# A change to a kernel

A Trainium2 kernel in raw Bass. Each change is traced through the code before it is run; then its result is given, and at the end why.

## The inputs

The reference program's inputs, by name, type and shape:

~~~text
x: float32 [12500, 256]
src: int32 [200000]
dst: int32 [200000]
edge_weight: float32 [200000]
L0_gnn_W1: float32 [256, 256]
L0_gnn_b1: float32 [256]
L0_gnn_W2: float32 [256, 256]
L0_gnn_b2: float32 [256]
L0_ffn_router_w: float32 [8, 256]
L0_ffn_w1: float32 [8, 256, 256]
L0_ffn_b1: float32 [8, 256]
L0_ffn_w2: float32 [8, 256, 256]
L0_ffn_b2: float32 [8, 256]
~~~

## The kernel

This version passes the check below. Parts that the changes do not touch are left out, as marked.

~~~python
from contextlib import ExitStack
import concourse.bass as bass
from concourse import mybir
F32 = mybir.dt.float32
I32 = mybir.dt.int32
U32 = mybir.dt.uint32
ALU = mybir.AluOpType
ACT = mybir.ActivationFunctionType
AX = mybir.AxisListType
P = 128
N, D, NEDGE, NEXP = 12500, 256, 200000, 8
KD = D // P
NB = -(-N // P)
NP = NB * P
LAST = N - (NB - 1) * P
GE = 512
GT = GE // P
R = 4
MR = 5
NI = 98
NG = NI * R
NT = NG * GT
LO, HI = 16, 6
W = LO * HI
GQ = 98
# ... lines 26 to 29 left out
PAD = P
DUMMY = PAD + NP
ACCW = DUMMY + P
DTOP, DNONE = NB + 1, NB
# ... lines 34 to 38 left out
YS = 14
SG = 8
QG = 4
ST = SG * GT
NS = NG // SG
SB = 10
# ... lines 45 to 51 stand in the diff
        return ctx.enter_context(nc.sbuf_tensor(name, shape, dt))
    def pb(name):
        return ctx.enter_context(nc.psum_tensor(name, [P, 512], F32))
    def sem(name):
        return ctx.enter_context(nc.semaphore(name))
# ... lines 57 to 67 stand in the diff
        return wbuf[0:GQ, n * GW:(n + 1) * GW].rearrange("q (c e) -> q c e", c=GC)
    dst_f, src_f, ew_g, rel_g = (edges_at(n) for n in range(4))
    dst_i, src_i = dst_f.bitcast(I32), src_f.bitcast(I32)
    at = [0]
    def behind(words, parts=P):
        v = wbuf[0:parts, at[0]:at[0] + words]
        at[0] += words
        return v
# ... lines 76 to 80 left out
    at[0] = 3 * GW
    winT = behind(GC * W, GQ)
    degT = behind(P, NB)
    mean2, dif, sq = behind(NB), behind(NB), behind(NB)
# ... lines 85 to 90 stand in the diff
    at2 = [0]
    def tile(words):
        v = work[:, at2[0]:at2[0] + words]
        at2[0] += words
        return v
    x2, tok, free, lin = tile(D), tile(D), tile(D), tile(D)
    tokS = [tile(KD * P).rearrange("p (k n) -> p k n", k=KD) for u in range(2)]
    front = [tile(D) for u in range(2)]
# ... lines 99 to 112 stand in the diff
    relT = sb("relT", [P, NT])
    ewT = sb("ewT", [P, NT])
    msg = sb("msg", [P, MR * GT, D])
    sel = sb("sel", [P, R * GT, W])
# ... lines 117 to 129 left out
    xrel = sb("xrel", [P, GT])
    ident = sb("ident", [P, P])
    iota = sb("iota", [P, P])
# ... lines 133 to 135 left out
    gbase = sb("gbase", [GQ, GC])
    gextra = sb("gextra", [GQ, GC])
    gcol = sb("gcol", [GQ, GC])
# ... lines 139 to 145 stand in the diff
    rwT = sb("rwT", [P, KD, NEXP])
    b1_s = sb("b1_s", [P, NEXP, KD])
# ... lines 148 to 157 stand in the diff
    halfi = sb("halfi", [P, 1], I32)
    rs = sb("rs", [P, 1])
# ... lines 160 to 170 left out
    part = [pb(f"part{i}") for i in range(2)]
    psG, psT = pb("psG"), pb("psT")
    psH = [pb(f"psH{i}") for i in range(2)]
    psY = [pb(f"psY{i}") for i in range(2)]
# ... lines 175 to 181 stand in the diff
    ps_tab, ps_h1, ps_y2 = psG[:, D:2 * D], psT[:, 0:D], psT[:, D:2 * D]
    ps_tok, ps_lg = psT[:, 0:D], psT[:, D:D + NEXP]
    held = {e: sem(f"held_{n}") for e, n in ((nc.vector, "dve"), (nc.scalar, "act"), (nc.tensor, "pe"), (nc.sync, "sp"), (nc.gpsimd, "pool"))}
    def hold(eng):
        eng.sem_inc(held[eng], 1)
# ... lines 187 to 192 left out
    s_const = sem("s_const")
    s_spare = sem("s_spare")
    s_wts = sem("s_wts")
    s_experts = sem("s_experts")
    s_chain = sem("s_chain")
# ... lines 198 to 201 left out
    s_edgeC = sem("s_edgeC")
# ... lines 203 to 226 left out
    s_rwt = sem("s_rwt")
    s_x = [sem(f"s_xin{j}") for j in range(NB // XS)]
    s_std = sem("s_std")
# ... lines 230 to 235 stand in the diff
    s_y1out = [sem(f"s_y1out{i}") for i in range(YS)]
    s_msg = [sem(f"s_msg{r}") for r in range(MR)]
    s_sel = sem("s_sel")
    s_part = sem("s_part")
    s_added = sem("s_added")
    s_xfree = [sem(f"s_xfree{l}") for l in range(2)]
    s_xidx = [sem(f"s_xidx{l}") for l in range(2)]
    s_xmsg = [sem(f"s_xmsg{l}") for l in range(2)]
    s_xsel = [sem(f"s_xsel{l}") for l in range(2)]
    s_xpart = [sem(f"s_xpart{l}") for l in range(2)]
# ... lines 246 to 255 left out
    s_y2C = sem("s_y2C")
    s_y2out = sem("s_y2out")
# ... lines 258 to 276 left out
    block = ctx.enter_context(nc.Block())
    def words(eng, ap, n, low, high, why="they were worked out of node numbers below N, within these bounds"):
        _, v = nc.values_load_multi_w_load_instructions(ap, engines=[eng.engine], min_val=low, max_val=high,
                                                        skip_runtime_bounds_check_because=why)
# ... lines 281 to 288 stand in the diff
        return words(eng, tslot[0:1, t, k - 1:k], 1, low, high)[0]
    class Slot:
        def __init__(self, k, u, pair=None, col=None, entry=None, row=None):
            self.k, self.u, self.pair = k, u, (k + u) // 2 if pair is None else pair
            self.col, self.entry, self.row = col, entry, row
    def late(eng, l, body):
        def places(n):
            if isinstance(n, int) and n == 0 and l == 1:
# ... lines 297 to 307 stand in the diff
        elif count > 0:
            eng.wait_ge(s, count)
    def stand(eng, slot):
# ... lines 311 to 317 left out
    def _(sp):
        sp.wait_ge(s_pads, 1)
        for dram, tile, landed in ((dst, dst_i, s_dst), (ew, ew_g, s_ew), (src, src_i, s_src)):
            sp.dma_start(tile[:, 0:FULLC, :], dram[0:FULLC * GQ * GE].rearrange("(c q e) -> q c e", q=GQ, e=GE)).then_inc(landed, 16)
            tail = dram[FULLC * GQ * GE:FULLC * GQ * GE + RESTQ * GE]
            sp.dma_start(tile[0:RESTQ, FULLC, :], tail.rearrange("(q e) -> q e", e=GE)).then_inc(landed, 16)
# ... lines 324 to 331 left out
        def further(l):
            with sp.Fori(0, NG) as g:
                sp.wait_ge(s_xfree[l], g + 1)
                hold(sp)
                sp.dma_start(xidx[:, :], srcT[:, bass.ds(g * GT, GT)]).then_inc(s_xidx[l], 16)
        def store_y2(s):
            sp.wait_ge(s_y2, s.k)
            wait(sp, s_y2out, s.k * 16 - 16)
            stand(sp, s)
            sp.dma_start(ytab[1][bass.ds(s.col - PAD, P), :], yS[s.u][:, :]).then_inc(s_y2out, 16)
        def load_x2(s):
            wait(sp, s_x2, s.k - 2)
            stand(sp, s)
            sp.dma_start(xS[s.u][:, :], x[bass.ds(s.row, P), :]).then_inc(s_xl[s.u], 16)
        def store_out(s):
            sp.wait_ge(s_yadd, s.k * NEXP)
            wait(sp, s_out, s.k * 16 - 16)
            stand(sp, s)
            sp.dma_start(out[bass.ds(s.row, P), :], res[s.u][:, :]).then_inc(s_out, 16)
# ... lines 351 to 366 stand in the diff
                slots[k] = Slot(k, k % 2, row=slot_word(sp, ROW, k))
                load_x2(slots[k])
            if k > 2:
                store_out(slots.pop(k - 2))
        with sp.If(general(sp) > 0):
            further(1)
            late(sp, 1, both)
            sp.wait_ge(s_out, (NI + NB) * 16)
        sp.wait_ge(s_out, NI * 16)
    @block.gpsimd
    def _(pool):
        pool.memset(ident[:, :], 0.0).then_inc(s_const, 1)
        pool.iota(iota[:, :], [[1, P]], base=0, channel_multiplier=0, allow_small_or_imprecise_dtypes=True).then_inc(s_const, 1)
# ... lines 380 to 385 stand in the diff
            pool.wait_ge(s_edgeC, 2 * (((t + 1) * ST - 1) // (GQ * GT)) + 2)
            pool.tensor_tensor(whi[:, h, :, :], whi[:, h, :, :], ewT[:, t * ST:(t + 1) * ST].unsqueeze(2).broadcast_to([P, ST, HI]),
                               ALU.mult).then_inc(s_whi, 1)
            if 2 * SB <= t < 2 * SB + GC:
# ... lines 390 to 395 stand in the diff
                for h in range(2):
                    pool.wait_ge(s_hieq, j * 2 + h + 1)
                    hold(pool)
# ... lines 399 to 401 left out
        for l in range(2):
            if l == 0:
                for k in range(YS):
# ... lines 405 to 420 stand in the diff
                    for j in range(GT):
# ... lines 422 to 428 stand in the diff
        for n, (a, c) in enumerate(turns):
            tile = (relT, ewT, srcT, dstT)[a]
            act.wait_ge(s_edgeT, n + 1)
            act.activation(tile[:, c * GQ * GT:(c + 1) * GQ * GT].rearrange("p (q j) -> p j q", j=GT),
                           (psH[n % 2])[:, 0:GT * GQ].rearrange("p (j q) -> p j q", j=GT), ACT.Copy).then_inc(s_edgeC, 1)
        act.wait_ge(s_gout, 3)
        with nc.allow_non_contiguous_dma(reason="784 words, once"):
            for n, t in enumerate((gmax, gbase, gextra)):
                act.dma_start(gtab[n, :].rearrange("(c q) -> q c", q=GQ), t[:, :]).then_inc(s_grow, 16)
        for l, (w, b) in enumerate(((gw1, gb1), (gw2, gb2))):
            act.dma_start(gw[l][:, :, :], w.rearrange("(k p) n -> p k n", p=P)).then_inc(s_wts, 16)
            act.dma_start(gb[l][:, :], b.rearrange("(o n) -> o n", o=1).broadcast_to([P, D])).then_inc(s_wts, 16)
# ... lines 441 to 443 left out
        act.dma_start(rows, gtab.rearrange("(o t) g -> o t g", o=1)).then_inc(s_gready, 16)
# ... lines 445 to 481 left out
        act.activation(cols[:, 0:OH], cbanks[0][0:W, 0:OH], ACT.Copy).then_inc(s_colsA, 1)
# ... lines 483 to 490 left out
        with nc.allow_non_contiguous_dma(reason="256 words, once"):
            act.dma_start(dtab.rearrange("b p -> p b"), dinv[:, NB - 2:NB]).then_inc(s_dtab, 16)
# ... lines 493 to 500 stand in the diff
                wait(act, s_y2C, s.k - 2)
            stand(act, s)
            act.activation(aggS[:, :, :], accT[:, :, bass.ds(s.col, P)], ACT.Copy).then_inc(s_agg[l], 1)
        def hidden1(s):
            act.wait_ge(s_h1T, s.k)
            wait(act, s_tab, s.k - 1)
            stand(act, s)
            act.activation(h1T[:, :, :], ps_h1.rearrange("p (k n) -> p k n", k=KD), ACT.Copy).then_inc(s_h1C, 1)
        def table2(s):
            act.wait_ge(s_tab, s.k)
            wait(act, s_y2out, (s.k - 2) * 16)
            wait(act, s_y2T, s.k - 2)
            stand(act, s)
            act.activation(yS[s.u][:, :], ps_tab, ACT.Copy).then_inc(s_y2, 1)
        def back(s, taken):
            act.wait_ge(s_y2T, s.k)
            act.wait_ge(s_agg[0], taken)
            stand(act, s)
            act.activation(accT[:, :, bass.ds(s.col, P)], ps_y2.rearrange("p (k n) -> p k n", k=KD), ACT.Copy).then_inc(s_y2C, 1)
# ... lines 520 to 530 left out
        def gelu(s, e):
            act.wait_ge(s_h, (s.k - 1) * NEXP + e + 1)
            wait(act, s_y, (s.k - 1) * NEXP + e - 1)
# ... lines 534 to 546 left out
            for e in range(NEXP):
                gelu(s, e)
# ... lines 549 to 568 stand in the diff
        for k in range(1, NI + 2):
            s = Slot(k, k % 2, col=slot_word(act, C2, k)) if k <= NI else None
            if last:
# ... lines 572 to 578 stand in the diff
                    gelu(last, e)
            if s:
# ... lines 581 to 590 left out
    def _(pe):
        pe.sem_inc(s_degmm, 2)
        pe.wait_ge(s_const, 3)
# ... lines 594 to 615 left out
        def node_columns(c):
            pe.wait_ge(s_winC, c + 1)
            pe.wait_ge(s_onehot, c + 1)
            for u in range(2):
                to = min(OC, (u + 1) * OH)
# ... lines 621 to 625 left out
        for t in range(NS):
# ... lines 627 to 629 left out
            for u in range(SG // QG):
                at_col = (t % SB * (SG // QG) + u) * QG * HI
                for k in range(GT):
                    lo4, hi4 = u * QG * GT + k * QG, slice(u * QG * GT + k, (u + 1) * QG * GT, GT)
                    m = pe.matmul(wbanks[t // SB][0:QG * LO, at_col:at_col + QG * HI],
# ... lines 635 to 640 stand in the diff
                pe.wait_ge(s_wts, 6 * 16)
                for k in range(KD):
                    pe.transpose(psT[:, k * NEXP:(k + 1) * NEXP], rw_s[:, k * P:(k + 1) * P], ident[0:NEXP, 0:NEXP])
                pe.transpose(psT[:, 32:32 + NEXP * KD], b1_r, ident[0:NEXP * KD, 0:NEXP * KD]).then_inc(s_rwt, 1)
# ... lines 645 to 649 left out
        pe.wait_ge(s_rwt, 3)
# ... lines 651 to 683 left out
        def sums(l, s):
# ... lines 685 to 741 left out
        def project(s, e):
            pe.wait_ge(s_gelu, (s.k - 1) * NEXP + e + 1)
            wait(pe, s_yadd, (s.k - 1) * NEXP + e - 1)
# ... lines 745 to 748 left out
        def products(slot, tile0, sel0):
            for h in range(KD):
                for j in range(GT):
                    m = pe.matmul(slot[:, h * W:(h + 1) * W], msg[:, tile0 + j, h * P:(h + 1) * P], sel[:, sel0 + j, :],
# ... lines 753 to 761 stand in the diff
            if l == 1:
# ... lines 763 to 777 stand in the diff
            turn_h1(s)
            table2(s)
            turn_y2(s)
        def late1(s):
# ... lines 782 to 784 left out
            for e in range(NEXP):
                hidden(s, e)
# ... lines 787 to 805 stand in the diff
        turn_y2(s)
# ... lines 807 to 820 stand in the diff
                group(1, R * i)
            if last:
# ... lines 823 to 858 left out
    def _(v):
        n_chain = [0]
        def link(ins):
            n_chain[0] += 1
            ins.then_inc(s_chain, 1)
            v.wait_ge(s_chain, n_chain[0])
        v.memset(dst_i[:, FULLC, :], N - 1)
        v.memset(src_i[:, FULLC, :], 0)
        v.memset(ew_g[:, FULLC, :], 0.0)
        v.memset(xblock(NB - 1), 0.0)
# ... lines 869 to 875 stand in the diff
        v.wait_ge(s_dst, 48)
        link(v.tensor_copy(dst_f, dst_i))
# ... lines 878 to 882 left out
        for c in range(GC):
            v.tensor_scalar(rel_g[:, c, :], dst_f[:, c, :], gbase[:, c:c + 1], None, ALU.subtract).then_inc(s_rel, 1)
        v.wait_ge(s_src, 48)
        v.tensor_copy(src_f, src_i).then_inc(s_srcf, 1)
        def digits(numbers, low, tiles=slice(0, NT), by_number=False):
            link(v.tensor_copy(hi_i[:, tiles], numbers[:, tiles]))
            to, frm = lo_i[:, tiles], hi_i[:, tiles]
            if by_number:
                to = to.rearrange("p (s k r) -> p s k r", k=GT, r=QG)
# ... lines 892 to 899 left out
        def ends():
# ... lines 901 to 910 left out
            v.sem_inc(s_gout, 3)
        def tables():
            v.wait_ge(s_gready, 16)
# ... lines 914 to 947 stand in the diff
        def statistics(i):
            v.wait_ge(s_x[2 * i // XS], XS * 16)
# ... lines 950 to 952 left out
        for t in range(NS):
            h = t % 2
            if (t + 1) * ST > have:
                v.wait_ge(s_edgeC, 2 * chunks + 1)
# ... lines 957 to 960 left out
            wait(v, s_wmm, t - 1)
# ... lines 962 to 969 left out
            if 3 * SB <= t < 3 * SB + GC:
                c = t - 3 * SB
                v.wait_ge(s_iota, c + 1)
                v.tensor_scalar(onehot[0:GQ, c, :], onehot[0:GQ, c, :], gcol[:, c:c + 1], None, ALU.is_equal).then_inc(s_onehot, 1)
# ... lines 974 to 985 left out
        v.wait_ge(s_square, NH)
        v.tensor_scalar(mean2[:, 1:NB:2], minus_mean, -2.0, None, ALU.mult)
# ... lines 988 to 998 stand in the diff
        with v.If(general(v) > 0):
            links_before = n_chain[0]
            digits(dstT, P.bit_length() - 1)
            v.sem_inc(s_digits, 1)
# ... lines 1003 to 1008 left out
        with v.Else():
            v.sem_inc(s_chain, n_chain[0] - links_before)
        link(v.tensor_scalar(degT, degs, 1.0, None, ALU.add))
        v.sem_inc(s_degT, 1)
# ... lines 1013 to 1018 left out
        v.sem_inc(s_dinv, 1)
        link(v.tensor_tensor(lnsc_f, lnscale, dinv[:, 0:NB], ALU.mult))
        link(v.scalar_tensor_tensor(lnbi_f, mean2, -0.5, lnsc_f, ALU.mult, ALU.mult))
        v.sem_inc(s_y1C, XS)
        for b in range(NB):
            wait(v, s_y1out[b % YS], b // YS * 16)
            wait(v, s_y1T, b - YS + 1)
# ... lines 1026 to 1032 stand in the diff
                                    ewT[:, g * GT + j:g * GT + j + 1], ALU.is_equal, ALU.mult)
            t.then_inc(s_sel, 1)
        def add(q, base):
# ... lines 1036 to 1067 stand in the diff
            def __init__(self, s):
                self.s, self.at, self.n = s, (s.k - 1) * CH, 0
            def __call__(self, ins):
                self.n += 1
                ins.then_inc(s_ln, 1)
                v.wait_ge(s_ln, self.at + self.n)
                stand(v, self.s)
            def end(self):
                assert self.n < CH
                v.sem_inc(s_ln, CH - self.n)
        def linear(l, s):
            v.wait_ge(s_lin[l], s.k)
            stand(v, s)
            v.scalar_tensor_tensor((lin, x2)[l][:, :], ps_lin, dinv[:, bass.ds(s.entry, 1)], gb[l][:, :], ALU.mult, ALU.add)\
                .then_inc(s_linD[l], 1)
        def hidden1(s):
            v.wait_ge(s_linD[0], s.k)
            wait(v, s_h1T, s.k - 1)
            stand(v, s)
            v.tensor_scalar(h1[:, :], lin[:, :], 0.0, dinv[:, bass.ds(s.entry, 1)], ALU.max, ALU.mult).then_inc(s_h1, 1)
# ... lines 1088 to 1168 left out
                share(s, e, NEXP)
        v.wait_ge(s_wts, 6 * 16)
# ... lines 1171 to 1208 stand in the diff
                    v.wait_ge(s_b2, NEXP * 16)
                for e in range(4):
# ... lines 1211 to 1260 left out
def kernel(**inputs):
# ... lines 1262 to 1266 left out
    for name in _INS:
        a = np.ascontiguousarray(inputs[name])
        arrays[f"in_{name}"] = a
        args.append(nc.dram_tensor(f"in_{name}", a.shape, mybir.dt.from_np(a.dtype), kind="ExternalInput").ap())
# ... lines 1271 to 1274 left out
~~~

## The check

Each version is built for the chip and then run in the instruction-level simulator with its race detector on. The run must end, and the outputs must be finite and agree with the reference within bounds. A version can fail by a data race, a semaphore race, a deadlock, NaN or inf, wrong values, a read of memory that it has not written, or a refusal by the build. The simulator fills memory that was never written with NaN and refuses most reads of bytes that still belong to an earlier tile.

## Change 1, to the kernel above

~~~diff
--- before.py
+++ after.py
@@ -45,7 +45,35 @@
 LOW = (W - LO) // LO
 OC = NP // LO + LOW
 OH = -(-OC // 2)
+DENSE = (27,)
+PH = len(DENSE)
+GD = sum(DENSE)
+ND = GD * GT
+FIRST = [sum(DENSE[:p]) for p in range(PH + 1)]
+WT = 4
+DW = 65
+KW = WT * NB
+TB = 6
+PER = [R - 1] * GD + [R] * (NI - GD)
+CUM = [sum(PER[:i]) for i in range(NI + 1)]
+NG1 = CUM[NI]
+NS1 = 98
+NSL = max(NS1, NI)
+RATE = 3
+assert NG1 == NG - GD and GD < NI and ND <= D and KW <= 512 and NS1 >= NI and GD <= GQ
 assert NB % 2 == 0 and NG * GE >= NEDGE and FULLC == GC - 1 and R * GT == 16 and NI == NB == YS * (NI // YS) == 2 * NS and NG == NS * SG == GQ * QG and QG == GC
+def dense_places():
+    tile_at, block_at, sum_at, n = [], [], [], R
+    for groups in DENSE:
+        tile_at += range(n, n + groups * GT)
+        n += groups * GT + 1
+        block_at += [n + b // RATE for b in range(NB)]
+        n = block_at[-1] + 1
+        sum_at.append(n)
+        n += 3
+    return tile_at, block_at, sum_at
+TILE_AT, BLOCK_AT, SUM_AT = dense_places()
+assert SUM_AT[-1] < NG1 - R
 def build(nc, x, src, dst, ew, gw1, gb1, gw2, gb2, rw, ew1, eb1, ew2, eb2, out):
     ctx = ExitStack()
     def sb(name, shape, dt=F32):
@@ -57,11 +85,12 @@
     ytab = [nc.dram_tensor(f"ytab{l}", [NP + l * P, D], F32).ap() for l in range(2)]
     gtab = nc.dram_tensor("gtab", [3, NG], F32).ap()
     dtab = nc.dram_tensor("dtab", [2, P], F32).ap()
+    ptab = nc.dram_tensor("ptab", [1, 1], F32).ap()
     accbuf = sb("accbuf", [P, KD * ACCW])
     accT = accbuf[:, :].rearrange("p (k n) -> p k n", k=KD)
-    spare = [accbuf[0:1, 0:P], accbuf[0:1, PAD + NP:PAD + NP + 2 * P], accbuf[0:1, KD * ACCW - P:KD * ACCW]]
-    ready, valid = spare[0][:, 0:NI], spare[2][:, 0:NI]
-    cmax, cmax_i = spare[1][:, 0:NI], spare[1][:, P:P + NI].bitcast(I32)
+    first_edge, final_edge = accT[:, 0, 0:PAD], accT[:, 1, 0:PAD]
+    valid = accbuf[0:1, PAD + NP:PAD + NP + 2 * P][:, 0:2 * NSL].rearrange("o (l s) -> o l s", l=2)
+    small = accbuf[0:1, KD * ACCW - P:KD * ACCW]
     wbuf = sb("wbuf", [P, 2 * NEXP * KD * D])
     GW = GC * GE
     def edges_at(n):
@@ -85,6 +114,12 @@
     lnscale, lnbias, lnsc_f, lnbi_f = behind(NB), behind(NB), dif, sq
     zeros = behind(3 * W)
     assert at[0] <= 4 * GW and GC * OC <= GC * 2 * OH
+    mat = wbuf[:, 0:(DW + WT - 1) * NB]
+    at[0] = (DW + WT - 1) * NB
+    key_s = [behind(KW) for u in range(2)]
+    low_s = [behind(P) for u in range(2)]
+    iota_k = behind(KW)
+    assert at[0] <= 4 * GW
     w1_s = wbuf[:, 0:NEXP * KD * D].rearrange("p (e k n) -> p e k n", e=NEXP, k=KD)
     w2_s = wbuf[:, NEXP * KD * D:].rearrange("p (e k n) -> p e k n", e=NEXP, k=KD)
     work = sb("work", [P, 11 * D])
@@ -99,14 +134,17 @@
     hS = tile(2 * KD * P).rearrange("p (u k n) -> p u k n", u=2, k=KD)
     aggS = tile(KD * P).rearrange("p (k n) -> p k n", k=KD)
     assert at2[0] == 11 * D
+    hS2 = work[:, 8 * D:10 * D]
+    rows_in = [front[0], front[1], hS2[:, 0:D], hS2[:, D:2 * D], x2, work[:, 5 * D:6 * D]]
+    assert len(rows_in) == TB
     at2[0] = 0
     def row(words):
         return tile(words)[0:1, :]
     rows = row(3 * NG).rearrange("o (t g) -> o t g", t=3)
     ones_row = row(NG)
     xcum = row(NG + 1)
-    taken = row(NI + 1)
-    slotf = row(5 * NI).rearrange("o (t s) -> o t s", t=5)
+    taken = row(2 * (NSL + 1)).rearrange("o (l s) -> o l s", l=2)
+    slotf = row(5 * NSL).rearrange("o (t s) -> o t s", t=5)
     plain = row(1)
     assert at2[0] <= 11 * D
     srcT = sb("srcT", [P, NT], I32)
@@ -139,7 +177,10 @@
     tbase = sb("tbase", [1, NG], I32)
     textra = sb("textra", [1, NG + 1], I32)
     tgeneral = sb("tgeneral", [1, 1], I32)
-    tslot = sb("tslot", [1, 5, NI], I32)
+    tslot = sb("tslot", [1, 5, NSL], I32)
+    tmat = sb("tmat", [1, ND], I32)
+    tcol = sb("tcol", [1, PH], I32)
+    is_plain = sb("is_plain", [P, 1])
     dinv = sb("dinv", [P, NB + 2])
     gw = [sb(f"gw{l}", [P, KD, D]) for l in range(2)]
     gb = [sb(f"gb{l}", [P, D]) for l in range(2)]
@@ -148,10 +189,12 @@
     b2_s = [*(gw[l][:, k, :] for l in range(2) for k in range(KD)), gb[0], lin, free, sb("b2_last", [P, D])]
     xS = [sb(f"xS{u}", [P, D]) for u in range(2)]
     yS = xS
+    past = xS[0][:, 0:ND]
     unread = [t.rearrange("p (k n) -> p k n", k=KD) for t in (xS[1][:, :], b2_s[-1][:, :])]
     h1, h1T = tok, tokS[0]
     res = [sb(f"res{u}", [P, D]) for u in range(2)]
     rw_s, b1_r = res[0][0:NEXP, :], res[1][0:NEXP * KD, 0:P]
+    low_t, key_t = res[0][:, 0:ND], res[1][:, 0:ND]
     st1 = sb("st1", [P, 6])
     mv1 = sb("mv1", [P, 2])
     var1 = sb("var1", [P, 1])
@@ -175,7 +218,8 @@
     y1banks = [*part, psG, *psH, *psY]
     wbanks, cbanks = [*part, psG, *psY], part
     degs, degsT = psT[0:NB, LOW * LO:LOW * LO + P], psT[:, 3 * W:3 * W + NB]
-    wide = [*part, *psH, *psY]
+    wide = [*part, *psH]
+    ps_first, ps_final = psT[:, 64:64 + ND], psT[:, D:D + ND]
     def sums_of(l, n):
         return wide[n % len(wide)] if l == 0 else part[n % 2]
     ps_lin = psG[:, 0:D]
@@ -230,6 +274,17 @@
     s_var = sem("s_var")
     s_dinv = sem("s_dinv")
     s_dtab = sem("s_dtab")
+    s_edges = sem("s_edges")
+    s_ends = sem("s_ends")
+    s_past = sem("s_past")
+    s_iotak = sem("s_iotak")
+    s_plain = sem("s_plain")
+    s_hot = sem("s_hot")
+    s_outer = sem("s_outer")
+    s_mat = sem("s_mat")
+    s_rowsin = [sem(f"s_rowsin{r}") for r in range(TB)]
+    s_block = sem("s_block")
+    s_dense = sem("s_dense")
     s_y1 = sem("s_y1")
     s_y1T = sem("s_y1T")
     s_y1C = sem("s_y1C")
@@ -281,8 +336,8 @@
         return v[0:n]
     def general(eng):
         return words(eng, tgeneral[0:1, 0:1], 1, 0, 1)[0]
-    def bases_at(eng, at_row):
-        return words(eng, tbase[0:1, bass.ds(at_row * R, R)], R, PAD - (W - LO), DUMMY - LO)
+    def bases_at(eng, group, n):
+        return words(eng, tbase[0:1, group:group + n], n, PAD - (W - LO), DUMMY - LO)
     C1, E1, C2, E2, ROW = range(5)
     def slot_word(eng, t, k):
         low, high = {C1: (PAD, DUMMY), E1: (0, NB + 1), C2: (PAD, DUMMY), E2: (0, NB + 1), ROW: (0, N - P)}[t]
@@ -297,11 +352,12 @@
                 return dict(col=PAD + N - P, entry=DTOP, row=N - P)
             c = n * -P + (NB - 1) * P
             return dict(col=c + PAD, entry=n * -1 + (NB - 1), row=c)
+        slots = (NS1, NI)[l]
         for n in range(2):
-            body(Slot(NI + 1 + n, (NI + 1 + n) % 2, **places(n)))
+            body(Slot(slots + 1 + n, (slots + 1 + n) % 2, **places(n)))
         with eng.Fori(1, NB // 2) as j:
             for u in range(2):
-                body(Slot(j * 2 + (NI + 1 + u), (NI + 1 + u) % 2, pair=j + (NI // 2 + 1), **places(j * 2 + u)))
+                body(Slot(j * 2 + (slots + 1 + u), (slots + 1 + u) % 2, pair=j + (NI // 2 + 1), **places(j * 2 + u)))
     def wait(eng, s, count):
         if not isinstance(count, int):
             eng.wait_ge(s, count)
@@ -351,16 +407,29 @@
         def both(s):
             load_x2(s)
             store_out(s)
+        def load_rows(j):
+            wait(sp, s_block, j - TB + 1)
+            b = j % NB
+            sp.dma_start(rows_in[j % TB], ytab[0][b * P:(b + 1) * P, :]).then_inc(s_rowsin[j % TB], 16)
         sp.wait_ge(s_tables, 2)
-        for k in range(1, NI + 1):
+        sp.dma_start(ptab, plain).then_inc(s_plain, 16)
+        sp.wait_ge(s_plain, 16)
+        sp.dma_start(is_plain[:, :], ptab.broadcast_to([P, 1])).then_inc(s_plain, 16)
+        for k in range(YS):
+            sp.wait_ge(s_y1out[k], NB // YS * 16)
+        for k in range(1, NS1 + 1):
+            if k < NI:
+                for j, n in enumerate(BLOCK_AT):
+                    if CUM[k] <= n < CUM[k + 1]:
+                        load_rows(j)
             store_y2(Slot(k, k % 2, col=slot_word(sp, C1, k)))
         with sp.If(general(sp) > 0):
             further(0)
             late(sp, 0, store_y2)
-            sp.wait_ge(s_y2out, (NI + NB) * 16)
-            sp.wait_ge(s_y2C, NI + NB)
-        sp.wait_ge(s_y2out, NI * 16)
-        sp.wait_ge(s_y2C, NI)
+            sp.wait_ge(s_y2out, (NS1 + NB) * 16)
+            sp.wait_ge(s_y2C, NS1 + NB)
+        sp.wait_ge(s_y2out, NS1 * 16)
+        sp.wait_ge(s_y2C, NS1)
         slots = {}
         for k in range(1, NI + 3):
             if k <= NI:
@@ -380,6 +449,9 @@
         pool.wait_ge(s_const, 2)
         pool.affine_select(out=ident[:, :], in_=ident[:, :], compare_op=ALU.not_equal, fill=1.0, base=0,
                            pattern=[[-1, P]], channel_multiplier=1).then_inc(s_const, 1)
+        pool.wait_ge(s_const, 3)
+        pool.tensor_copy(first_edge, ident[:, 0:1].broadcast_to([P, P])).then_inc(s_edges, 1)
+        pool.tensor_copy(final_edge, ident[:, P - 1:P].broadcast_to([P, P])).then_inc(s_edges, 1)
         for t in range(NS):
             h = t % 2
             pool.wait_ge(s_wheq, t + 1)
@@ -390,6 +462,7 @@
                 pool.wait_ge(s_edgeC, NTR)
                 pool.iota(onehot[:, t - 2 * SB, :], [[1, OC]], base=0, channel_multiplier=0,
                           allow_small_or_imprecise_dtypes=True).then_inc(s_iota, 1)
+        pool.iota(iota_k, [[1, KW]], base=0, channel_multiplier=0, allow_small_or_imprecise_dtypes=True).then_inc(s_iotak, 1)
         pool.wait_ge(s_tables, 1)
         with pool.If(general(pool) > 0):
             with pool.Fori(0, NT // (2 * DT)) as j:
@@ -405,16 +478,16 @@
                     pool.wait_ge(s_y1out[k], NB // YS * 16)
                 pool.wait_ge(s_y1T, NB)
             else:
-                pool.wait_ge(s_y2out, NI * 16)
-            for n in range(NG):
-                q, g = l * NG + n, NG - 1 - n
+                pool.wait_ge(s_y2out, NS1 * 16)
+            for n in range((NG1, NG)[l]):
+                q, g = l * NG1 + n, NG - 1 - n
                 r = q % MR
                 wait(pool, s_part, q - MR + 1)
                 for j in range(GT):
                     pool.indirect_dma_start(msg[:, r * GT + j, :], None, ytab[l], bass.IndirectOffsetOnAxis(
                         ap=srcT[:, g * GT + j:g * GT + j + 1].bitcast(U32), axis=0)).then_inc(s_msg[r], 16)
             with pool.If(general(pool) > 0):
-                pool.wait_ge(s_part, (l + 1) * NG)
+                pool.wait_ge(s_part, NG1 + l * NG)
                 with pool.Fori(0, NG) as g:
                     pool.wait_ge(s_xidx[l], g * 16 + 16)
                     hold(pool)
@@ -422,7 +495,7 @@
                         pool.indirect_dma_start(msg[:, j, :], None, ytab[l], bass.IndirectOffsetOnAxis(
                             ap=xidx[:, j:j + 1].bitcast(U32), axis=0)).then_inc(s_xmsg[l], 16)
                 if l == 0:
-                    pool.wait_ge(s_y2out, (NI + NB) * 16)
+                    pool.wait_ge(s_y2out, (NS1 + NB) * 16)
     @block.scalar
     def _(act):
         act.preload_act_table(ACT.Square)
@@ -493,8 +566,6 @@
         act.wait_ge(s_dtab, 16)
         top_rows = dtab.rearrange("b p -> (b p)")[LAST:LAST + P].rearrange("(p o) -> p o", o=1)
         act.dma_start(dinv[:, DTOP:DTOP + 1], top_rows).then_inc(s_dtab, 16)
-        act.dma_start(w1_s, ew1.rearrange("e (k p) n -> p e k n", p=P)).then_inc(s_experts, 16)
-        act.dma_start(w2_s, ew2.rearrange("e (k p) n -> p e k n", p=P)).then_inc(s_experts, 16)
         def sums(l, s):
             wait(act, s_lin[l], s.k - 1)
             if l == 0:
@@ -549,20 +620,24 @@
         act.wait_ge(s_tables, 2)
         act.wait_ge(s_spare, 16)
         s = None
-        for k in range(1, NI + 2):
-            last, s = s, Slot(k, k % 2, col=slot_word(act, C1, k)) if k <= NI else None
+        for k in range(1, NS1 + 2):
+            last, s = s, Slot(k, k % 2, col=slot_word(act, C1, k)) if k <= NS1 else None
             if last:
                 hidden1(last)
                 table2(last)
-            if s:
-                act.wait_ge(s_added, k * R)
+            if k == NI:
+                act.wait_ge(s_dense, PH)
+                act.dma_start(w1_s, ew1.rearrange("e (k p) n -> p e k n", p=P)).then_inc(s_experts, 16)
+                act.dma_start(w2_s, ew2.rearrange("e (k p) n -> p e k n", p=P)).then_inc(s_experts, 16)
+            if s:
+                act.wait_ge(s_added, CUM[min(k, NI)])
                 sums(0, s)
             if last:
-                back(last, min(k, NI))
+                back(last, min(k, NS1))
         with act.If(general(act) > 0):
             act.wait_ge(s_xdone[0], 1)
             late(act, 0, late0)
-        act.wait_ge(s_y2C, NI)
+        act.wait_ge(s_y2C, NS1)
         for e in range(NEXP):
             act.dma_start(b2_s[e][:, :], eb2[e:e + 1, :].broadcast_to([P, D])).then_inc(s_b2, 16)
         last = None
@@ -572,7 +647,7 @@
                 gelu(last, 0)
                 gelu(last, 1)
             if s:
-                act.wait_ge(s_added, NG + k * R)
+                act.wait_ge(s_added, NG1 + k * R)
                 sums(1, s)
             if last:
                 for e in range(2, NEXP - 1):
@@ -635,6 +710,11 @@
                                   wlo[:, h, lo4:lo4 + QG, :].rearrange("p r n -> p (r n)"), whi[:, h, hi4, :],
                                   start=(k == 0), stop=(k == GT - 1))
             m.then_inc(s_wmm, 1)
+            if t == SB:
+                pe.wait_ge(s_edges, 2)
+                pe.wait_ge(s_edgeC, 1)
+                pe.matmul(ps_first, first_edge, relT[:, 0:ND], start=True, stop=True)
+                pe.matmul(ps_final, final_edge, relT[:, 0:ND], start=True, stop=True).then_inc(s_ends, 1)
             if t + 2 < NTR:
                 turn(t + 2)
             if t == 3 * SB:
@@ -753,9 +833,10 @@
                                   start=(j == 0), stop=(j == GT - 1))
             return m
         def group(l, n):
-            q, r = l * NG + n, n % R
+            q = l * NG1 + n
+            r = q % R
             m = q % MR
-            if l == 0 and n % 2 == 0:
+            if l == 0 and n % 2 == 0 and n + 1 < NG1:
                 pe.wait_ge(s_msg[(q + 1) % MR], ((q + 1) // MR + 1) * (16 * GT))
             pe.wait_ge(s_msg[m], (q // MR + 1) * (16 * GT))
             pe.wait_ge(s_sel, q + 1)
@@ -763,15 +844,25 @@
                 pe.wait_ge(s_added, q - 1)
             products(sums_of(l, n), m * GT, r * GT).then_inc(s_part, 1)
         def further(l):
-            with pe.Fori(0, NG) as g:
+            def windows(x0, x1):
+                with pe.Fori(x0, x1) as n:
+                    pe.wait_ge(s_xsel[l], n + 1)
+                    hold(pe)
+                    products(part[0], 0, 0).then_inc(s_xpart[l], 1)
+            whole = GD if l == 0 else 0
+            if whole:
+                with pe.Fori(0, whole) as g:
+                    x0, x1 = words(pe, textra[0:1, bass.ds(g, 2)], 2, 0, NG * (NP // W + 1), why=None)
+                    pe.wait_ge(s_xmsg[l], g * (16 * GT) + 16 * GT)
+                    hold(pe)
+                    windows(x0 + g, x1 + g + 1)
+                    hold(pe)
+            with pe.Fori(whole, NG) as g:
                 x0, x1 = words(pe, textra[0:1, bass.ds(g, 2)], 2, 0, NG * (NP // W + 1), why=None)
                 pe.wait_ge(s_xmsg[l], g * (16 * GT) + 16 * GT)
                 hold(pe)
                 with pe.If(x1 > x0):
-                    with pe.Fori(x0, x1) as n:
-                        pe.wait_ge(s_xsel[l], n + 1)
-                        hold(pe)
-                        products(part[0], 0, 0).then_inc(s_xpart[l], 1)
+                    windows(x0 + whole, x1 + whole)
                 hold(pe)
         def late0(s):
             sums(0, s)
@@ -787,19 +878,40 @@
                 if e:
                     project(s, e - 1)
             project(s, NEXP - 1)
+        def outer(b):
+            pe.wait_ge(s_hot, b + 1)
+            wait(pe, s_mat, b - 1)
+            pe.matmul(psY[b % 2][:, 0:KW], low_s[b % 2], key_s[b % 2], start=True, stop=True).then_inc(s_outer, 1)
+        def dense(j):
+            p, b = divmod(j, NB)
+            if b == 0:
+                pe.wait_ge(s_mat, FIRST[p + 1] * GT)
+            pe.wait_ge(s_rowsin[j % TB], (j // TB + 1) * 16)
+            for k in range(KD):
+                m = pe.matmul(psY[k][:, 0:DW], rows_in[j % TB][:, k * P:(k + 1) * P], mat[:, b:b + (DW - 1) * NB + 1:NB],
+                              start=b == 0, stop=b == NB - 1)
+            m.then_inc(s_block, 1)
+        def group1(n):
+            group(0, n)
+            for b, at_n in enumerate(TILE_AT):
+                if at_n == n:
+                    outer(b)
+            for j, at_n in enumerate(BLOCK_AT):
+                if at_n == n:
+                    dense(j)
         s = None
-        for i in range(NI + 1):
+        for i in range(NS1 + 1):
             last, s = s, Slot(i, i % 2) if i else None
             if i < NI:
-                group(0, R * i)
-                group(0, R * i + 1)
+                group1(CUM[i])
+                group1(CUM[i] + 1)
             if s:
                 sums(0, s)
             if last:
                 turn_y2(last)
             if i < NI:
-                group(0, R * i + 2)
-                group(0, R * i + 3)
+                for n in range(CUM[i] + 2, CUM[i + 1]):
+                    group1(n)
             if s:
                 turn_h1(s)
                 table2(s)
@@ -807,14 +919,15 @@
         with pe.If(general(pe) > 0):
             further(0)
             late(pe, 0, late0)
-            pe.wait_ge(s_y2C, NI + NB)
-        pe.wait_ge(s_y2C, NI)
-        pe.wait_ge(s_experts, 32)
+            pe.wait_ge(s_y2C, NS1 + NB)
+        pe.wait_ge(s_y2C, NS1)
         last = None
         for i in range(NI + 2):
             s = Slot(i, i % 2) if 0 < i <= NI else None
             g = i < NI
             if last:
+                if last.k == 1:
+                    pe.wait_ge(s_experts, 32)
                 hidden(last, 0)
                 hidden(last, 1)
             if g:
@@ -869,7 +982,7 @@
         v.memset(xS[0][:, :], 0.0).then_inc(s_pads, 1)
         v.memset(ones_row, 1.0)
         v.memset(dinv[:, NB:NB + 2], 0.0)
-        v.memset(taken[0:1, 0:1], 0.0)
+        v.memset(taken[0:1, :, 0:1], 0.0)
         v.memset(xcum[0:1, 0:1], 0.0)
         for l in range(2):
             v.sem_inc(s_xfree[l], 1)
@@ -914,34 +1027,65 @@
             link(v.tensor_tensor_scan(xcum[0:1, 1:NG + 1], ones_row[0:1, :], rows[0:1, 2, :], 0.0, ALU.mult, ALU.add))
             link(v.tensor_copy(textra[:, :], xcum[:, :]))
             link(v.tensor_scalar(tbase[:, :], rows[0:1, 1, :], float(PAD), None, ALU.add))
-            link(v.tensor_reduce(ready[0:1, :], rows[0:1, 0, :].rearrange("o (i r) -> o i r", r=R), axis=AX.X, op=ALU.max))
-            link(v.tensor_tensor_scan(cmax[0:1, :], ones_row[0:1, 0:NI], ready[0:1, :], 0.0, ALU.mult, ALU.max))
-            link(v.tensor_copy(cmax_i, cmax))
-            link(v.tensor_scalar(cmax_i, cmax_i, P.bit_length() - 1, None, ALU.arith_shift_right))
-            link(v.tensor_copy(cmax, cmax_i))
-            v.memset(ready[0:1, NI - 1:NI], float(NB))
-            link(v.tensor_scalar(ready[0:1, 0:NI - 1], cmax[0:1, NI - 2::-1], -1.0, float(NB - 1), ALU.mult, ALU.add))
-            link(v.tensor_tensor_scan(taken[0:1, 1:NI + 1], ones_row[0:1, 0:NI], ready[0:1, :], 0.0, ALU.add, ALU.min))
+            v.wait_ge(s_ends, 1)
+            v.wait_ge(s_rwt, 3)
+            v.wait_ge(s_spare, 16)
+            v.tensor_tensor(past, relT[:, 0:ND], ps_first, ALU.subtract).then_inc(s_past, 1)
+            d0 = rows[0:1, 2, 0:ND]
+            link(v.tensor_tensor(d0.rearrange("o (g j) -> o g j", j=GT), relT[0:1, 0:ND].rearrange("o (g j) -> o g j", j=GT),
+                                 rows[0:1, 1, 0:GD].unsqueeze(2).broadcast_to([1, GD, GT]), ALU.add))
+            begins, fits = small[:, 0:PH], small[:, PH:2 * PH + 1]
+            for p in range(PH):
+                v.tensor_copy(begins[:, p:p + 1], d0[:, FIRST[p] * GT:FIRST[p] * GT + 1])
+            link(v.tensor_tensor(rows[0:1, 1, 0:ND], ps_final[0:1, :], relT[0:1, 0:ND], ALU.subtract))
+            link(v.tensor_reduce(fits[:, PH:PH + 1], rows[0:1, 1, 0:ND], axis=AX.X, op=ALU.max))
+            link(v.tensor_scalar(fits[:, PH:PH + 1], fits[:, PH:PH + 1], float(WT - 1), None, ALU.is_le))
+            for p in range(PH):
+                tiles = slice(FIRST[p] * GT, FIRST[p + 1] * GT)
+                v.tensor_scalar(d0[:, tiles], d0[:, tiles], begins[:, p:p + 1], 0.0, ALU.subtract, ALU.max)
+                link(v.tensor_tensor(fits[:, p:p + 1], rows[0:1, 0, FIRST[p + 1] - 1:FIRST[p + 1]], begins[:, p:p + 1], ALU.subtract))
+            link(v.tensor_scalar(fits[:, 0:PH], fits[:, 0:PH], float(DW - 1), None, ALU.is_le))
+            link(v.tensor_scalar(tmat[:, :], d0, float(DW - 1), float(NB), ALU.min, ALU.mult))
+            link(v.tensor_scalar(tcol[:, :], begins, float(PAD), None, ALU.add))
+            top_dst, block = rows[0:1, 2, :], rows[0:1, 0, 0:2 * NSL].rearrange("o (l s) -> o l s", l=2)
+            block_i = rows[0:1, 1, 0:2 * NSL].rearrange("o (l s) -> o l s", l=2).bitcast(I32)
+            link(v.tensor_tensor_scan(top_dst, ones_row[0:1, :], rows[0:1, 0, :], 0.0, ALU.mult, ALU.max))
+            v.memset(block, 0.0)
+            three, four = NG - 1 - PER[0], NG - 1 - CUM[GD + 1]
+            v.tensor_copy(block[:, 0, 0:GD], top_dst[:, three - (GD - 1) * PER[0]:three + 1:PER[0]][:, ::-1])
+            v.tensor_copy(block[:, 0, GD:NI - 1], top_dst[:, four - (NI - 2 - GD) * R:four + 1:R][:, ::-1])
+            link(v.tensor_copy(block[:, 1, 0:NI - 1], top_dst[:, R - 1:NG - R:R][:, ::-1]))
+            link(v.tensor_copy(block_i, block))
+            link(v.tensor_scalar(block_i, block_i, P.bit_length() - 1, None, ALU.arith_shift_right))
+            link(v.tensor_copy(block, block_i))
+            link(v.tensor_scalar(block, block, -1.0, float(NB - 1), ALU.mult, ALU.add))
+            link(v.memset(block[:, :, NI - 1:NSL], float(NB)))
+            for l in range(2):
+                link(v.tensor_tensor_scan(taken[0:1, l, 1:NSL + 1], ones_row[0:1, 0:NSL], block[0:1, l, :], 0.0, ALU.add, ALU.min))
             link(v.tensor_scalar(plain, xcum[0:1, NG:NG + 1], 0.0, None, ALU.is_equal))
-            link(v.tensor_scalar(valid[0:1, 0:1], taken[0:1, NI:NI + 1], float(NB), None, ALU.is_equal))
-            link(v.tensor_tensor(plain, plain, valid[0:1, 0:1], ALU.mult))
+            link(v.tensor_reduce(fits[:, 0:1], fits, axis=AX.X, op=ALU.min))
+            link(v.tensor_tensor(plain, plain, fits[:, 0:1], ALU.mult))
+            for l, slots_of in enumerate((NS1, NI)):
+                link(v.tensor_scalar(fits[:, 0:1], taken[0:1, l, slots_of:slots_of + 1], float(NB), None, ALU.is_equal))
+                link(v.tensor_tensor(plain, plain, fits[:, 0:1], ALU.mult))
             link(v.tensor_scalar(tgeneral[:, :], plain, -1.0, 1.0, ALU.mult, ALU.add))
             v.sem_inc(s_tables, 1)
         def slots():
             link(v.tensor_scalar(taken, taken, plain, None, ALU.mult))
-            first, after = taken[0:1, 0:NI], taken[0:1, 1:NI + 1]
+            first, after = taken[0:1, :, 0:NSL], taken[0:1, :, 1:NSL + 1]
             link(v.tensor_tensor(valid, after, first, ALU.subtract))
-            link(v.tensor_scalar(slotf[0:1, E1, :], first, 1.0, None, ALU.add))
-            link(v.tensor_tensor(slotf[0:1, E1, :], slotf[0:1, E1, :], valid, ALU.mult))
+            first1, first2 = first[:, 0, :], first[:, 1, :]
+            link(v.tensor_scalar(slotf[0:1, E1, :], first1, 1.0, None, ALU.add))
+            link(v.tensor_tensor(slotf[0:1, E1, :], slotf[0:1, E1, :], valid[:, 0, :], ALU.mult))
             link(v.tensor_scalar(slotf[0:1, C1, :], slotf[0:1, E1, :], -float(P), float(DUMMY), ALU.mult, ALU.add))
             link(v.tensor_scalar(slotf[0:1, E1, :], slotf[0:1, E1, :], -1.0, float(NB), ALU.mult, ALU.add))
-            link(v.tensor_scalar(slotf[0:1, ROW, :], first, -float(P), float(NP - P), ALU.mult, ALU.add))
+            link(v.tensor_scalar(slotf[0:1, ROW, :], first2, -float(P), float(NP - P), ALU.mult, ALU.add))
             link(v.tensor_scalar(slotf[0:1, ROW, :], slotf[0:1, ROW, :], float(N - P), None, ALU.min))
             link(v.tensor_scalar(slotf[0:1, C2, :], slotf[0:1, ROW, :], float(PAD - DUMMY), None, ALU.add))
-            link(v.tensor_tensor(slotf[0:1, C2, :], slotf[0:1, C2, :], valid, ALU.mult))
+            link(v.tensor_tensor(slotf[0:1, C2, :], slotf[0:1, C2, :], valid[:, 1, :], ALU.mult))
             link(v.tensor_scalar(slotf[0:1, C2, :], slotf[0:1, C2, :], float(DUMMY), None, ALU.add))
-            link(v.tensor_scalar(slotf[0:1, E2, :], first, 0.0, float(DTOP - NB + 1), ALU.is_equal, ALU.mult))
-            link(v.tensor_tensor(slotf[0:1, E2, :], slotf[0:1, E2, :], first, ALU.subtract))
+            link(v.tensor_scalar(slotf[0:1, E2, :], first2, 0.0, float(DTOP - NB + 1), ALU.is_equal, ALU.mult))
+            link(v.tensor_tensor(slotf[0:1, E2, :], slotf[0:1, E2, :], first2, ALU.subtract))
             link(v.tensor_scalar(slotf[0:1, E2, :], slotf[0:1, E2, :], float(NB - 1), None, ALU.add))
             link(v.tensor_copy(tslot[:, :, :], slotf))
             v.sem_inc(s_tables, 1)
@@ -988,11 +1132,11 @@
         link(v.tensor_scalar(lnscale[:, 1:NB:2], square_sum, 1.0 / D, EPS, ALU.mult, ALU.add))
         v.sem_inc(s_var, 1)
         tables()
+        slots()
         v.wait_ge(s_cols, 1)
         v.tensor_copy(cols[:, OH:OC], cbanks[1][0:W, 0:OC - OH]).then_inc(s_colsD, 1)
         v.wait_ge(s_std, 1)
         link(v.reciprocal(lnscale, lnscale))
-        slots()
         link(v.memset(accT[:, :, 0:PAD], 0.0))
         link(v.memset(accT[:, :, DUMMY:ACCW], 0.0))
         v.wait_ge(s_deg, 1)
@@ -1026,7 +1170,7 @@
             v.tensor_scalar(y1[:, b % YS, :].rearrange("p (k n) -> p k n", k=KD), xblock(b), lnsc_f[:, b:b + 1], lnbi_f[:, b:b + 1],
                             ALU.mult, ALU.add).then_inc(s_y1, 1)
         def selection(q):
-            g, r = NG - 1 - q % NG, q % R
+            g, r = NG - 1 - (q if q < NG1 else q - NG1), q % R
             wait(v, s_part, q - R + 1)
             for j in range(GT):
                 t = v.tensor_scalar(sel[:, r * GT + j, :], iota[:, 0:W], relT[:, g * GT + j:g * GT + j + 1],
@@ -1036,32 +1180,47 @@
             v.wait_ge(s_part, q + 1)
             wait(v, s_added, q)
             to = accT[:, :, bass.ds(base, W)]
-            v.tensor_tensor(to, to, sums_of(q // NG, q % NG)[:, 0:KD * W].rearrange("p (k w) -> p k w", k=KD), ALU.add).then_inc(s_added, 1)
+            sums = sums_of(0, q) if q < NG1 else sums_of(1, q - NG1)
+            v.tensor_tensor(to, to, sums[:, 0:KD * W].rearrange("p (k w) -> p k w", k=KD), ALU.add).then_inc(s_added, 1)
         def further(l):
-            with v.Fori(0, NG) as g:
+            def windows(g, base, x0, x1):
+                with v.Fori(x0, x1) as n:
+                    v.tensor_scalar(xrel[:, :], xrel[:, :], float(W), None, ALU.add)
+                    v.drain()
+                    for j in range(GT):
+                        v.tensor_scalar(sel[:, j, :], iota[:, 0:W], xrel[:, j:j + 1], ewT[:, bass.ds(g * GT + j, 1)],
+                                        ALU.is_equal, ALU.mult)
+                    v.drain()
+                    v.sem_inc(s_xsel[l], 1)
+                    v.wait_ge(s_xpart[l], n + 1)
+                    hold(v)
+                    at_col = v.snap(base - (n - x0) * W).with_bounds(min_val=0, max_val=DUMMY - LO)
+                    to = accT[:, :, bass.ds(at_col, W)]
+                    v.tensor_tensor(to, to, part[0][:, 0:KD * W].rearrange("p (k w) -> p k w", k=KD), ALU.add)
+                    v.drain()
+            def begin(g):
                 x0, x1 = words(v, textra[0:1, bass.ds(g, 2)], 2, 0, NG * (NP // W + 1), why=None)
-                base = words(v, tbase[0:1, bass.ds(g, 1)], 1, PAD - (W - LO), DUMMY - LO)[0]
-                v.tensor_copy(xrel[:, :], relT[:, bass.ds(g * GT, GT)])
-                v.drain()
-                with v.If(x1 > x0):
-                    with v.Fori(x0, x1) as n:
-                        v.tensor_scalar(xrel[:, :], xrel[:, :], float(W), None, ALU.add)
-                        v.drain()
-                        for j in range(GT):
-                            v.tensor_scalar(sel[:, j, :], iota[:, 0:W], xrel[:, j:j + 1], ewT[:, bass.ds(g * GT + j, 1)],
-                                            ALU.is_equal, ALU.mult)
-                        v.drain()
-                        v.sem_inc(s_xsel[l], 1)
-                        v.wait_ge(s_xpart[l], n + 1)
-                        hold(v)
-                        at_col = v.snap(base - (n - x0 + 1) * W).with_bounds(min_val=0, max_val=DUMMY - W)
-                        to = accT[:, :, bass.ds(at_col, W)]
-                        v.tensor_tensor(to, to, part[0][:, 0:KD * W].rearrange("p (k w) -> p k w", k=KD), ALU.add)
-                        v.drain()
+                return words(v, tbase[0:1, bass.ds(g, 1)], 1, PAD - (W - LO), DUMMY - LO)[0], x0, x1
+            def end(g):
                 hold(v)
                 v.wait_ge(s_xmsg[l], g * (16 * GT) + 16 * GT)
                 hold(v)
                 v.sem_inc(s_xfree[l], 1)
+            whole = GD if l == 0 else 0
+            if whole:
+                with v.Fori(0, whole) as g:
+                    base, x0, x1 = begin(g)
+                    v.tensor_scalar(xrel[:, :], relT[:, bass.ds(g * GT, GT)], float(W), None, ALU.subtract)
+                    v.drain()
+                    windows(g, base, x0 + g, x1 + g + 1)
+                    end(g)
+            with v.Fori(whole, NG) as g:
+                base, x0, x1 = begin(g)
+                v.tensor_copy(xrel[:, :], relT[:, bass.ds(g * GT, GT)])
+                v.drain()
+                with v.If(x1 > x0):
+                    windows(g, base - W, x0 + whole, x1 + whole)
+                end(g)
             v.drain()
             v.sem_inc(s_xdone[l], 1)
         class Chain:
@@ -1171,38 +1330,76 @@
         v.wait_ge(s_y1C, NB // 2 + XS)
         for r in range(R):
             selection(r)
+        v.wait_ge(s_past, 1)
+        link(v.tensor_scalar(low_t.bitcast(I32), srcT[:, 0:ND], P - 1, None, ALU.bitwise_and))
+        link(v.tensor_copy(low_t, low_t.bitcast(I32)))
+        link(v.tensor_scalar(key_t.bitcast(I32), srcT[:, 0:ND], P.bit_length() - 1, None, ALU.arith_shift_right))
+        link(v.tensor_copy(key_t, key_t.bitcast(I32)))
+        link(v.scalar_tensor_tensor(key_t, past, float(NB), key_t, ALU.mult, ALU.add))
+        v.wait_ge(s_iotak, 1)
+        v.wait_ge(s_plain, 32)
+        link(v.memset(mat, 0.0))
+        def hot(b):
+            wait(v, s_outer, b - 1)
+            v.tensor_scalar(low_s[b % 2], iota[:, :], low_t[:, b:b + 1], None, ALU.is_equal)
+            v.tensor_scalar(key_s[b % 2], iota_k, key_t[:, b:b + 1], ewT[:, b:b + 1], ALU.is_equal, ALU.mult).then_inc(s_hot, 1)
+        def to_matrix(b, place):
+            v.wait_ge(s_outer, b + 1)
+            wait(v, s_mat, b)
+            to = mat[:, bass.ds(place, KW)]
+            v.tensor_tensor(to, to, psY[b % 2][:, 0:KW], ALU.add).then_inc(s_mat, 1)
+        def dense_sums(p, column):
+            v.wait_ge(s_block, (p + 1) * NB)
+            for k in range(KD):
+                to = accT[:, k, bass.ds(column, DW)]
+                t = v.scalar_tensor_tensor(to, psY[k][:, 0:DW], is_plain[:, 0:1], to, ALU.mult, ALU.add)
+            t.then_inc(s_dense, 1)
+            if p + 1 < PH:
+                link(v.memset(mat, 0.0))
         for i in range(NI):
             s = Slot(i, i % 2, entry=slot_word(v, E1, i)) if i else None
-            bases = bases_at(v, NI - 1 - i)
-            for r in range(R):
-                q = i * R + r
-                add(q, bases[R - 1 - r])
-                if q + R < NG:
+            bases = bases_at(v, NG - CUM[i + 1], PER[i])
+            built = [b for b, n in enumerate(TILE_AT) if CUM[i] <= n + 1 < CUM[i + 1]]
+            places = words(v, tmat[0:1, built[0]:built[-1] + 1], len(built), 0, (DW - 1) * NB) if built else []
+            for r in range(PER[i]):
+                q = CUM[i] + r
+                add(q, bases[PER[i] - 1 - r])
+                if q + R < NG1:
                     selection(q + R)
                 if s and r == 1:
                     linear(0, s)
                     hidden1(s)
-        s = Slot(NI, NI % 2, entry=slot_word(v, E1, NI))
-        linear(0, s)
-        hidden1(s)
+                for b, n in enumerate(TILE_AT):
+                    if n + 1 == q:
+                        to_matrix(b, places[b - built[0]])
+                for p, n in enumerate(SUM_AT):
+                    if n == q:
+                        dense_sums(p, words(v, tcol[0:1, p:p + 1], 1, PAD, DUMMY)[0])
+                for b, n in enumerate(TILE_AT):
+                    if n - 1 == q:
+                        hot(b)
+        for k in range(NI, NS1 + 1):
+            s = Slot(k, k % 2, entry=slot_word(v, E1, k))
+            linear(0, s)
+            hidden1(s)
         with v.If(general(v) > 0):
             further(0)
             late(v, 0, late0)
-            v.wait_ge(s_y2C, NI + NB)
+            v.wait_ge(s_y2C, NS1 + NB)
         for r in range(R):
-            selection(NG + r)
-        v.wait_ge(s_y2C, NI)
+            selection(NG1 + r)
+        v.wait_ge(s_y2C, NS1)
         v.wait_ge(s_dtab, 32)
         last = None
         for i in range(NI + 2):
             s = Slot(i, i % 2, entry=slot_word(v, E2, i)) if 0 < i <= NI else None
-            bases = bases_at(v, NI - 1 - i) if i < NI else None
+            bases = bases_at(v, NG - (i + 1) * R, R) if i < NI else None
             then = Chain(s) if s else None
             def turn(r):
                 if bases:
-                    q = NG + i * R + r
+                    q = NG1 + i * R + r
                     add(q, bases[R - 1 - r])
-                    if q + R < 2 * NG:
+                    if q + R < NG1 + NG:
                         selection(q + R)
             if last:
                 if last.k == 1:
~~~

### Trace

1. Hunks in order.
- Constants: GD=27, ND=108, DW=65, KW=392, TB=6, PER=[3]*27+[4]*71, NG1=365, NS1=NSL=98.
- `ptab`; `first_edge`, `final_edge`, `valid`, `small` in accbuf.
- `mat`, `key_s`, `low_s`, `iota_k` in wbuf; `rows_in` in `work`; `taken`, `tmat`, `tcol`, `is_plain`.
- `past` on xS[0]; `low_t`, `key_t` on res; `wide` loses psY; `ps_first`, `ps_final` in psT.
- New semaphores; `bases_at(group, n)`; `late` slot counts.
- SP: `plain` round trip, `load_rows`.
- Pool: edge copies, `iota_k`, NG1 counts.
- ACT: expert loads moved behind `s_dense`.
- PE: two matmuls at t==SB, `outer`, `dense`, `group1`, `further`, moved `s_experts` wait.
- DVE: new `tables`, `slots()` earlier, `hot`, `to_matrix`, `dense_sums`, `further`.

2. Constants. TILE_AT=4..111. n=4+109=113, so BLOCK_AT=113+b//3=113..145 and SUM_AT=[146]<361. CUM[27]=81 and CUM[98]=81+284=365=392−27. The asserts hold.

3. Space.
- GC=4, GW=2048. `mat` is 68·98=6664 words; adding 784+256+392 gives 8096≤8192.
- Rows in `work`: 1176+392+393+198+490+1=2650≤2816.
- `to_matrix` reaches 64·98+392=6664, and `dense` reads up to column 97+6272=6369.
- SBUF grows by about 440 bytes for `tmat`, `tcol` and `is_plain`. The total cannot be formed from the printed lines.

4. Edge matmuls. `first_edge` broadcasts ident[:,0:1], so ps_first[m,c]=relT[0,c] and ps_final[m,c]=relT[127,c].
- Pool waits `s_const` 3 first. PE waits `s_edges` 2 and `s_edgeC` 1.
- `turns` is left out. The waits on 2c+1 (DVE) and 2c+2 (pool, for ewT) fit relT chunk 0 being the first turn.
- psT columns 64..171 and 256..363 avoid the t==30 transposes (columns 0..47). Both matmuls use start=True and nothing accumulates, so cleared bits cost no data.
- DVE reads after `s_ends` 1 and `s_rwt` 3. `memset(accT[:, :, 0:PAD])` also follows `s_ends`.

5. Do the `degs` writes (psT columns 80..207) race DVE's psT reads in `tables()`? PE waits on `s_colsD` are left out. `tensor_copy(cols…).then_inc(s_colsD)` follows `tables()`, and the linked `ps_final` read comes after the `ps_first` read. `past` in xS[0] waits `s_spare` 16.

6. Dense pipeline counts.
- hot(b) runs at q=b+3, outer(b) after group b+4, to_matrix(b) at q=b+5.
- `hot` waits `s_outer` b−1, so outer(b−2), the last reader of that parity, is done. `outer` waits `s_mat` b−1, which frees psY[b%2].
- At q=5: add(5) needs group 5, which follows outer(0), which needs hot(0) at q=3. No cycle forms.
- `dense(0)` waits `s_mat` 108, reached at q=112. `dense_sums` waits `s_block` 98.
- ACT reloads wbuf only after `s_dense` 1.

7. Register slots for `places`. i=1 (q 3..5): built=[0]. i=2 (q 6..8): built=[1,2,3]. i=34 (CUM 109..112): built=[104..107]. The indices match the q of each `to_matrix`.

8. `wide` now has four banks, and layer 0 has no `s_added` wait in `group`. Group q waits `s_sel` q+1. selection(q) is issued on DVE directly after add(q−4), which read the same bank. The increment sits on a later instruction of the vector queue, which the Trainium skill ("PSUM — Partial Sum Buffer") states is strict FIFO. It is a write after read ordered through that queue, with no explicit wait.

9. SP rows. load_rows(0) falls in k=35 (113..116, j=0..11). j=6 waits `s_block` 1. PE reaches group 113 after i=34, needing only store_y2 of slots ≤34, which SP issued earlier. dense(6) at group 115 comes after `sums(0, 35)`, which needs `s_added` CUM[35]=113 and is met. Each `rows_in` slot has its own semaphore.

10. Does `iota_k` overwrite live data? It lies at wbuf words 6664+784+256=7704..8095.
- The region from 3·GW=6144 first holds `rel_g` (to 8191), then winT 384, degT 128 and three blocks of 98, giving 6950.
- Lines 76 to 80 are left out. `lnscale`, `lnbias` and `zeros` then add 484, giving 7434.
- The unchanged assert `GC * OC <= GC * 2 * OH` suggests other tenants, but their offsets are not printed.
- The pool iota follows `pool.wait_ge(s_edgeC, NTR)`, so all turns of `rel_g` are finished. That closes the `rel_g` overlap.

11. Does `memset(mat)` race earlier users? It covers 0..6663, including `onehot` and winT. It comes after DVE's `s_y1C` wait and after `selection(r)`. ACT statistics and PE node columns finished upstream of `dinv`, so the order holds.

12. Does `rows_in` overlap `plain`? `tile` order: x2 0, tok 256, free 512, lin 768, tokS 1024 and 1280, front 1536 and 1792, hS 2048..2559, aggS 2560..2815.
- The rows are: `rows` 0..1175, ones 1176..1567, xcum 1568..1960, taken 1961..2158, slotf 2159..2648, `plain` 2649.
- `plain` lies in aggS. SP waits `s_plain` 16 and DVE waits `s_plain` 32 before any add. ACT's first aggS write waits `s_added` 3, so it follows the DMA read.
- Loads into `rows_in` wait `s_tables` 2 and the `s_y1out` counts.

13. Unlinked DVE pairs in `tables()`. The Trainium skill ("VectorE: DVE Perf Modes") warns that a same-engine read after write needs a semaphore.
- With PH=1, `tensor_copy(begins…)` is unlinked, but three links precede its read.
- `v.tensor_scalar(d0…)` is followed by a link, then the `tmat` read.
- `link(scan top_dst)` writes rows[2], and d0's reads are linked before it.
- Next come `v.memset(block, 0.0)` and `v.tensor_copy(block[:, 0, 0:GD], …)`. These write the same bytes with no wait between them. The first link comes only after the third copy.
- This is a write after write on one FIFO queue. The Trainium skill does not say it is unsafe. In the earlier code, the unlinked memset of `ready[NI-1:NI]` touched columns disjoint from the next write, so this overlap is new.

14. `s_plain`. The first DMA reaches 16, SP waits for it, and the second DMA brings 32. No wait can be met by two different increments.

15. Slot readiness. Slot k's limit in `block` comes from `top_dst`, the highest destination over the groups below index NG−CUM[k]. `three`=388 gives 388, 385, … for slots 1..27. `four`=391−85=306 is slot 28, down to 306−69·4=30 for slot 97, where CUM[97]=361 gives 30. Slot 98 gets NB. The dense sums land at q=146 in columns of the lowest nodes. ACT reads that block at slot 98, after `s_dense`.

16. Is `plain` true? `fits` needs each tile's destination span ≤3 and the 27 groups' span ≤64. That depends on the data. With about 16 edges per node, 128 edges span about 8 nodes, so the test would fail unless low nodes are denser. The general path then applies: `is_plain`=0 and `further(0)` does groups below 27 whole. Its window ids x0+g..x1+g run on without gaps, and both engines use the same ids. `at_col` starts at base with xrel=rel, which is consistent.

17. Weighing. Counts, banks and aliases close on printed lines, and no cycle appeared. The open risks are the same-queue overlap in step 13, the four-bank reuse in step 8, and the unprinted wbuf tenants near `iota_k`. The riskiest new access is the expert reload over `mat`, closed by `act.wait_ge(s_dense, PH)`. No fault is certain, so a pass is the forecast, with a data race next.

Verdict before the run: it passes the check (chance of passing: 52 in 100).

### Result

The version failed with a data race.

~~~text
RaceCondition: Single-core race (core 0)
WRITE(work) without proper synchronization with prior op WRITE(work) which is DVE instruction #227, but this WRITE is only synchronized with DVE instructions through #226.
Prior Instruction I-41984 : DVE Memset wait:S[s_chain]>=51 out=[dt.float32@work_set:[[2816, 1], [1, 196]]] mode=Const constant=0 
Current Instruction I-41985 : DVE TensorCopy out=[dt.float32@work_set:[[2816, 1], [1, 27]]] in=[dt.float32@work_set+1172:[[2816, 1], [-3, 27]]] 
~~~

## Trying a fix

Step 13 found this overlap. The prior write is `v.memset(block, 0.0)`, 196 words; the current one is the 27-word copy from offset 1172 = 784 + 388. The scan is #226, the memset #227. The repair must order the copies after the memset; linking the memset does so.

~~~diff
--- before.py
+++ after.py
@@ -1051,5 +1051,5 @@
             block_i = rows[0:1, 1, 0:2 * NSL].rearrange("o (l s) -> o l s", l=2).bitcast(I32)
             link(v.tensor_tensor_scan(top_dst, ones_row[0:1, :], rows[0:1, 0, :], 0.0, ALU.mult, ALU.max))
-            v.memset(block, 0.0)
+            link(v.memset(block, 0.0))
             three, four = NG - 1 - PER[0], NG - 1 - CUM[GD + 1]
             v.tensor_copy(block[:, 0, 0:GD], top_dst[:, three - (GD - 1) * PER[0]:three + 1:PER[0]][:, ::-1])
~~~

The link makes the queue wait for the memset before all three copies, which write disjoint columns and need no waits among themselves. One more chain count is balanced, because `tables` lies outside the branch that compensates `s_chain`. Other unlinked writes there touch separate bytes or meet a link before their readers. The remaining risk is a second fault hidden until now: the left-out tenants near `iota_k`, or the dense pipeline, which this run may not have reached. Chance of passing: 72 in 100.

The patched version passed the check.

The pass confirms that the missing wait was the fault and that no second fault hid behind it in this check; the patched version was not run on a chip. It cures the fault by real ordering, one increment and one wait. The whole change stays. That nothing live near `iota_k` is overwritten rests on the pass alone, since lines 76 to 80 are left out. The pass does not tell which value `plain` took.

## Why change 1 failed

The deciding rule comes from the message: two vector-engine writes to the same bytes need a synchronization between them, such as an increment and a wait, and queue order alone does not count. Before the change, the unlinked `v.memset(ready[0:1, NI - 1:NI], float(NB))` wrote a column that the next instruction left alone, so no such pair stood there.

The Trainium skill ("VectorE: DVE Perf Modes") measures stale reads after a same-engine write, which is a different hazard. Harm on a chip from these two writes is not settled.

The trace in hindsight. Step 13 reached the exact pair: "These write the same bytes with no wait between them." It also noted that the overlap was new. It then set the pair aside for want of a rule against it, and took the FIFO queue for an ordering of the two writes, which the message did not accept. Step 17 listed it as an open risk and still concluded "No fault is certain". It called the expert reload over `mat` the riskiest new access, although the pair in step 13 had nothing but the queue behind it. It also said that the aliases close on printed lines, while step 10 had left the tenants near `iota_k` open.

The printed code pointed the other way. No increment and wait order the pair on any schedule, and the same function links `link(v.tensor_scalar(block, block, -1.0, float(NB - 1), ALU.mult, ALU.add))` before `link(v.memset(block[:, :, NI - 1:NSL], float(NB)))` overwrites part of its output.

Step 8 also leaned on the FIFO queue, for a write after read across two engines, but there an increment on a later instruction of the queue and a wait on the other engine do stand between the two. The patched version keeps those lines and passes; that pass settles nothing about the chip. Step 11 placed `onehot` inside `mat` although its definition is left out. Step 16 left the `fits` test undecided, and no run shows which path is taken.

To carry over. When a raw Bass change adds a vector-engine memset followed by instructions that overwrite part of the same bytes, check that an increment and a wait, or another real synchronization such as the `v.drain()` that `further` uses, stand between them. The race detector did not accept queue order on one engine for this write after write.
